# A change to a kernel

A Trainium2 kernel in Tile. Each change is traced through the code before it is run; then its result is given, and at the end why.

## The inputs

From the reference program:

~~~python
kernel_name = 'mk_adj_resnorm_d2_adj_128_08a8eb'
_drawn_inputs = setup_inputs
def setup_inputs(seed: int = 0):
    np.random.seed(seed)
    _w = jnp.asarray
    def _rec_inputs():
        import jax
        import jax.numpy as jnp
        _gk = jax.random.key(seed)
        x = -0.000929 + 1 * jax.random.normal(jax.random.fold_in(_gk, 1), (2708, 128), jnp.float32)
        _w = (1.0 + jnp.arange(2708, dtype=jnp.float32)) ** -0.5
        _w = _w / _w.mean()
        _pij = jnp.clip(0.00590842 * _w[:, None] * _w[None, :], 0.0, 1.0)
        _a = jax.random.uniform(jax.random.fold_in(_gk, 2), (2708, 2708)) < _pij
        _af = _a.astype(jnp.float32)
        adj = _af
        return x, adj
    x, adj = _rec_inputs()
    def _L0_gnn_setup():
        import jax, jax.numpy as jnp
        import numpy as np
        N, D = (8192, 128)
        EDGE_PROB = 0.005
        COS_EPS = 1e-08
        key = jax.random.key(seed)
        kx, ka = jax.random.split(key)
        x = jax.random.normal(kx, (N, D), dtype=jnp.float32)
        adj = (jax.random.uniform(ka, (N, N)) < EDGE_PROB).astype(jnp.float32)
        return {'t': jnp.float32(0.0), 'x': x, 'adj': adj, 'alpha': jnp.float32(0.5), 'beta': jnp.float32(1.0)}
    _L0_gnn_all = _L0_gnn_setup()
    _L0_gnn_in = {k: v for k, v in _L0_gnn_all.items() if k in ('t', 'alpha', 'beta', )}
    del _L0_gnn_all
    def _L1_gnn_setup():
        import jax, jax.numpy as jnp
        import numpy as np
        N_NODE = 4096
        N_FEA_IN = 128
        N_FEA_OUT = 128
        key = jax.random.key(seed)
        k_x, k_a, k_w, k_att = jax.random.split(key, 4)
        stdv_w = 1.0 / np.sqrt(N_FEA_OUT)
        stdv_a = 1.0 / np.sqrt(2 * N_FEA_OUT)
        X = jax.random.normal(k_x, (N_NODE, N_FEA_IN), dtype=jnp.float32)
        A = jax.random.uniform(k_a, (N_NODE, N_NODE), dtype=jnp.float32)
        W = jax.random.uniform(k_w, (N_FEA_IN, N_FEA_OUT), minval=-stdv_w, maxval=stdv_w, dtype=jnp.float32)
        a = jax.random.uniform(k_att, (1, 2 * N_FEA_OUT), minval=-stdv_a, maxval=stdv_a, dtype=jnp.float32)
        return {'X': X, 'A': A, 'W': W, 'a': a}
    _L1_gnn_all = _L1_gnn_setup()
    _L1_gnn_in = {k: v for k, v in _L1_gnn_all.items() if k in ('W', 'a', )}
    del _L1_gnn_all
    return {
        "x": x,
        "adj": adj,
        "L0_gnn_t": _L0_gnn_in["t"],
        "L0_gnn_alpha": _L0_gnn_in["alpha"],
        "L0_gnn_beta": _L0_gnn_in["beta"],
        "L1_gnn_W": _L1_gnn_in["W"],
        "L1_gnn_a": _L1_gnn_in["a"],
    }
def setup_inputs(seed=0):
    import zlib
    import numpy as np
    out = dict(_drawn_inputs(seed))
    spreads = {}
    factors = {}
    for name, (base, spread) in spreads.items():
        noise = np.random.default_rng([zlib.crc32(name.encode()), seed]).standard_normal(out[name].shape)
        drawn = base * np.exp(spread * noise) if base else spread * noise
        out[name] = jnp.asarray(drawn.astype(out[name].dtype))
    for name, factor in factors.items():
        out[name] = (out[name] * factor).astype(out[name].dtype)
    return out
~~~

## The kernel

This version passes the check below. Parts that the changes do not touch are left out, as marked.

~~~python
from contextlib import ExitStack
import concourse.bass as bass
import concourse.tile as tile
from concourse import mybir
from concourse.bass import ts
from concourse.masks import make_identity
from concourse._compat import with_exitstack
F32 = mybir.dt.float32
AF = mybir.ActivationFunctionType
ALU = mybir.AluOpType
AX = mybir.AxisListType
PSUM = bass.MemoryType.PSUM
P = 128
N = 2708
D = 128
NB = (N + P - 1) // P
NP = NB * P
LAST = N - (NB - 1) * P
SW = 512
NS = (N + SW - 1) // SW
LN_EPS = 1e-5
# ... lines 22 to 30 stand in the diff
KEPT = 3
LIMIT = 16.0
STEEP = 30.0
@with_exitstack
def grouped(
    ctx: ExitStack,
    tc: tile.TileContext,
    x: bass.AP,
    adj: bass.AP,
    adj_t: bass.AP,
    alpha: bass.AP,
    beta: bass.AP,
# ... lines 43 to 48 stand in the diff
    def pool(name, bufs=1, space=None, side="left", stack=ctx):
        kw = {"space": space} if space else {}
        return stack.enter_context(
            tc.tile_pool(name=name, bufs=bufs, side=side, reuse_waits="tile", **kw)
        )
    const = pool("const")
    small = pool("small", 4)
    def width(s):
        return min(SW, N - s * SW)
    def blocks(s):
        return min(SW // P, NB - s * (SW // P))
    def valid(ib):
        return LAST if ib == NB - 1 else P
    x_rows = x.rearrange("(b p) d -> p b d", p=P)
    late = pool("late", side="right")
    l0 = ExitStack()
    lps = ExitStack()
    lp = pool("lp", side="right", stack=lps)
    x_sb = lp.tile([P, NB, D], F32, name="x_sb")
    parts = ((0, 4), (4, NB))
    for b0, b1 in parts:
        nc.sync.dma_start(x_sb[:, b0:b1, :], x_rows[:, b0:b1, :])
    ident = const.tile([P, P], F32, name="ident")
    make_identity(nc, ident)
    ones = const.tile([P, P], F32, name="ones")
    nc.gpsimd.memset(ones, 1.0)
    eps = const.tile([P, 1], F32, name="eps")
    nc.gpsimd.memset(eps, LN_EPS)
    w_sb = const.tile([P, D], F32, name="w_sb")
    nc.scalar.dma_start(w_sb, w)
    a_sb = const.tile([P, 2], F32, name="a_sb")
    nc.scalar.dma_start(a_sb, a_t)
    beta_sb = const.tile([P, 1], F32, name="beta_sb")
    nc.scalar.dma_start(beta_sb, beta.to_broadcast([P, 1]))
# ... lines 83 to 85 left out
    nc.scalar.dma_start(sig, alpha.to_broadcast([P, 1]))
    nc.scalar.activation(sig, sig, AF.Exp, scale=-1.0)
    nc.vector.tensor_scalar(sig, sig, 1.0, None, ALU.add)
    nc.vector.reciprocal(sig, sig)
    wa_bc = const.tile([P, 2, P], F32, name="wa_bc")
    def counted(name, pattern, base, step, size):
        t = const.tile([P, size], F32, name=name)
# ... lines 93 to 97 left out
    col = counted("col", [[1, P]], 0, 0, P)
    bound_no = counted("bound_no", [[1, Q]], 1, 0, Q)
    node = counted("node", [[P, NB]], 0, 1, NB)
    pad = const.tile([P, NB], F32, name="pad")
    nc.vector.tensor_scalar(pad, node, N - 0.5, 1e6, ALU.is_gt, ALU.mult)
    from_n = const.tile([P, NB], F32, name="from_n")
    nc.vector.tensor_scalar(from_n, node, float(-N), None, ALU.add)
    after_node = const.tile([P, 2], F32, name="after_node")
    nc.vector.tensor_scalar(after_node, node[:, 0:2], 1.0, None, ALU.add)
    after = const.tile([P, P], F32, name="after")
    nc.gpsimd.affine_select(
        out=after, in_=ones, compare_op=ALU.is_gt, fill=0.0, base=0,
        pattern=[[1, P]], channel_multiplier=-1,
    )
    going = const.tile([P, NG, NB], F32, name="going")
    nc.gpsimd.memset(going, 1.0)
    nc.gpsimd.memset(going[:, :, 0], 0.0)
    row0, row1, rest, head = (
        const.tile([P, 1], F32, name=n) for n in ("row0", "row1", "rest", "head")
    )
    nc.vector.tensor_scalar(row0, node[:, 0:1], 0.0, None, ALU.is_equal)
# ... lines 119 to 126 stand in the diff
        at = small.tile([P, 1], F32, tag="at", name="at")
        nc.vector.tensor_scalar(
            at, node[:, 0:1], 32.0 * q + 1, 0.25, ALU.is_equal, ALU.mult
        )
        nc.vector.tensor_tensor(floor, floor, at, ALU.add)
    deg = const.tile([P, NB], F32, name="deg")
    dis = const.tile([P, NB], F32, name="dis")
    live = const.tile([P, NB], F32, name="live")
    cnt = const.tile([P, NS, 2, 2], F32, name="cnt")
    theta = const.tile([P, 2], F32, name="theta")
    ntheta = const.tile([P, 2], F32, name="ntheta")
    latest = {}
    def pinned(engine, op, *args, **kwargs):
        with ExitStack() as e:
            if engine in latest:
                e.enter_context(tc.issue_after(latest[engine].ins))
            latest[engine] = op(*args, **kwargs)
    strict = []
    def mm(op, *args, **kwargs):
        if strict:
# ... lines 147 to 152 stand in the diff
        return t.unsqueeze(1).to_broadcast([P, m, n])
    def to_rows(acc, v, nb, ps):
        t = lp.tile([P, SW], F32, tag="to_rows", name="tr_sb", bufs=2)
        if v < nb * P:
            nc.gpsimd.memset(t[:, v : nb * P], 0.0)
        nc.scalar.copy(t[:, :v], acc[:, :v])
        rows = ps.tile([P, SW // P, P], F32, tag="tp", name="tr_ps")
        for b in range(nb):
            mm(nc.tensor.transpose, rows[:, b, :], t[:, ts(b, P)], ident)
        return rows
    def layernorm_stats(h, nb):
# ... lines 164 to 178 stand in the diff
    strip_b = pool("strip_b", stack=l0)
    def load_strip(s, pl, pieces=2):
        v = width(s)
        t = pl.tile([P, NB, v if s == NS - 1 else SW], F32, tag="strip", name=f"strip{s}")
        src = adj_t[:, s * SW : s * SW + v].rearrange("(b p) i -> p b i", p=P)
        for k in range(pieces):
            h0, h1 = NB * k // pieces, NB * (k + 1) // pieces
            nc.sync.dma_start(t[:, h0:h1, :v], src[:, h0:h1, :])
        return t
    att = lp.tile([P, NB, D], F32, name="att")
    nc.vector.tensor_scalar(att, x_sb, sig, -1.0, ALU.mult, ALU.mult)
    order = (2, 3, 4, 5, 0, 1)
    strips = {}
    pss = ExitStack()
    ps_acc = pool("ps_acc", 2, PSUM, stack=pss)
    ps_tp = pool("ps_tp", 2, PSUM, stack=pss)
    with ExitStack() as es:
        pa = pool("pa", stack=es)
        pz = pool("pz", 4, stack=es)
        pn = pool("pn", 2, stack=es)
        ps_mm = pool("ps_mm", 4, PSUM, stack=es)
# ... lines 200 to 202 left out
        xn = pn.tile([P, NB, P], F32, tag="row", name="xn")
        xn_t = pa.tile([P, NP], F32, name="xn_t")
        ss = small.tile([P, NB], F32, tag="ss", name="ss", bufs=1)
        strips[order[0]] = load_strip(order[0], strip_a, 4)
        for b0, b1 in parts:
            xs, r = x_sb[:, b0:b1, :], ss[:, b0:b1]
            nc.vector.tensor_tensor(xn[:, b0:b1, :], xs, xs, ALU.mult)
            nc.vector.tensor_reduce(r, xn[:, b0:b1, :], AX.X, ALU.add)
# ... lines 211 to 216 left out
        for s in range(NS):
            nb = blocks(s)
            tp = ps_tp.tile([P, SW // P, P], F32, tag="tp", name="xn_ps")
# ... lines 220 to 231 left out
        def attended(s, acc, total):
            v, nb = width(s), blocks(s)
            sums = ps_tp.tile([P, SW // P, P], F32, tag="tp", name="sums")
# ... lines 235 to 241 left out
            rows = to_rows(acc, v, nb, ps_tp)
            for b in range(nb):
                ib = s * 4 + b
# ... lines 245 to 248 left out
        wt_ps = ps_mm.tile([P, SW], F32, tag="mm", name="wt_ps")
# ... lines 250 to 252 left out
        wa_ps = ps_mm.tile([P, SW], F32, tag="mm", name="wa_ps")
# ... lines 254 to 258 left out
        spread_ps = ps_mm.tile([P, SW], F32, tag="mm", name="spread_ps")
# ... lines 260 to 271 left out
        for b, far, op in ((0, -100.0, ALU.is_lt), (1, 100.0, ALU.is_gt)):
            edge = pa.tile([P, 1], F32, name=f"edge{b}")
            lim = 0.5 if b == 0 else Q - 1.5
# ... lines 275 to 281 left out
        for n, s in enumerate(order):
            v, nb = width(s), blocks(s)
            st = strips[s]
# ... lines 285 to 288 left out
            acc = ps_acc.tile([P, SW], F32, tag="acc", name="att_acc")
# ... lines 290 to 293 left out
            for jb in range(NB):
                sim = ps_mm.tile([P, SW], F32, tag="mm", name="sim")
# ... lines 296 to 310 left out
                nc.gpsimd.tensor_tensor(
                    total[:r, :v], total[:r, :v], p_t[:r, :v], ALU.add
# ... lines 313 to 318 left out
                if n == NS - 1 and jb == 11:
                    nc.vector.tensor_scalar(live, deg, 0.0, None, ALU.is_gt)
                    nc.vector.tensor_scalar(dis, deg, 1.0, None, ALU.max)
                    nc.scalar.activation(dis, dis, AF.Sqrt)
                    nc.vector.reciprocal(dis, dis)
                if n == NS - 1 and jb in (15, 18, 20, 21):
                    b0 = 0 if jb == 15 else scaled
                    scaled = jb + 1 if jb == NB - 1 else jb - 1
                    xs = x_sb[:, b0:scaled, :]
                    nc.vector.tensor_tensor(
                        xs, xs,
                        dis[:, b0:scaled].unsqueeze(2).to_broadcast([P, scaled - b0, D]),
                        ALU.mult,
                    )
            ended = (s, acc, total)
    es = ExitStack()
    strip_c = pool("strip_c", stack=l0)
    nat = pool("nat", 3, stack=l0)
    work2 = pool("work2", 2, stack=es)
    ps_tot = pool("ps_tot", 1, PSUM, side="right", stack=l0)
    ps_mm = pool("ps_mm2", 2, PSUM, stack=es)
    x1 = late.tile([P, NB, D], F32, name="x1")
    sc_p = late.tile([P, NB], F32, name="sc_p")
    sr_p = late.tile([P, NB], F32, name="sr_p")
    sr_b = late.tile([P, NP], F32, name="sr_b")
    low = late.tile([P, NB], F32, name="low")
# ... lines 345 to 351 stand in the diff
    early = KEPT * SW // 4
    def total_early(kb):
        a = nat.tile([P, KEPT * SW], F32, tag="nat", name="nat")
        nc.gpsimd.dma_start(a, adj_t[ts(kb, P), : KEPT * SW])
        for q in range(4):
            mm(
                nc.tensor.matmul, tot[32 * q : 32 * q + 32, 0, :early], e2_w[:, kb, :],
                a[:, q * early : (q + 1) * early],
                start=(kb == 0), stop=(kb == NB - 1),
                tile_position=(0, 32 * q), skip_group_check=True,
            )
    def total_kept(kb):
        for q in range(NS - KEPT):
            s = KEPT + q
            mm(
                nc.tensor.matmul, tot[32 * q : 32 * q + 32, 1, : width(s)], e2_w[:, kb, :],
                strips[s][:, kb, : width(s)],
                start=(kb == 0), stop=(kb == NB - 1),
                tile_position=(0, 32 * q), skip_group_check=True,
            )
# ... lines 372 to 379 stand in the diff
    others = [(total_early, kb) for kb in range(10, NB)]
    def fill(pattern):
# ... lines 382 to 387 stand in the diff
    for s in range(NS):
        v, nb = width(s), blocks(s)
        if 2 <= s + 1 < NS - 1:
            strips[s + 1] = load_strip(s + 1, homes[s + 1])
        st = strips[s]
        acc = ps_acc.tile([P, SW], F32, tag="acc", name="dif_acc")
        for jb in range(NB):
            nc.tensor.matmul(
                acc[:, :v],
                x_sb[:, jb, :],
                st[:, jb, :v],
                start=(jb == 0),
                stop=(jb == NB - 1),
            )
        if s == 0:
            attended(*ended)
        if s == NS - 1:
            strict.append(s)
        rows = to_rows(acc, v, nb, ps_tp)
# ... lines 407 to 414 stand in the diff
        for b in range(nb):
            ib = s * 4 + b
            normalized(x1[:, ib, :], h, mv, rstd, b, valid(ib))
        wide = nb * P
        if strict:
            fill("ekkk")
        tp = ps_tp.tile([P, SW // P, P], F32, tag="tp", name="x1_ps")
# ... lines 422 to 429 stand in the diff
        for k, lim, op in ((1, ntheta, ALU.is_ge), (0, theta, ALU.is_le)):
            pb = ps_mm.tile([P, SW], F32, tag="mm", name="sb_ps")
            mm(
                nc.tensor.matmul, pb[:, :wide], wa_bc[:, k, :], x1_t[:, :wide],
                start=True, stop=True,
# ... lines 435 to 456 stand in the diff
                nc.tensor.matmul, pn[:, b, :], x1_t[:, ts(b, P)], w_sb,
# ... lines 458 to 464 stand in the diff
        )
# ... lines 466 to 472 stand in the diff
    l1 = ExitStack()
    tab = pool("tab", side="right", stack=l1)
    sort = ExitStack()
    tmp = pool("tmp", side="right", stack=sort)
# ... lines 477 to 538 stand in the diff
        dve(
            "tensor_tensor_scan",
            run.rearrange("p g b -> p (g b)"), going.rearrange("p g b -> p (g b)"),
            hot.rearrange("p g b -> p (g b)"), 0.0, ALU.mult, ALU.add,
        )
        of = tab.tile([P, NG], F32, name=name + "_of")
        dve("tensor_copy", of, run[:, :, NB - 1])
        ahead = ps_x.tile([P, SW], F32, tag="ahead", name="ahead", bufs=2)
# ... lines 547 to 624 stand in the diff
    def gather_xw(g):
        nc.gpsimd.indirect_dma_start(
            out=xws[:, g, :],
            out_offset=None,
            in_=xw_d[:, :],
            in_offset=bass.IndirectOffsetOnAxis(ap=j_no[:, g : g + 1], axis=0),
# ... lines 631 to 646 stand in the diff
    tails = flow.tile([P, NG, N - TAIL], F32, name="tails")
    ps_num = pool("ps_num", 3, PSUM, stack=l1)
# ... lines 649 to 676 stand in the diff
    logs, nums = {}, {}
    def log_of(g, i0, i1):
        return tails[:, g, :] if i0 == TAIL else logs[g][:, i0:i1]
    def multiply(g, s, i0, i1):
        num = nums[g, s] = ps_num.tile([P, SW], F32, tag="num", name="num")
        mm(
            nc.tensor.matmul, num[:, : i1 - i0], wt[:, g, :], ring[g % RING][:, i0:i1],
            start=True, stop=True,
        )
    def carry(g, s, i0, i1):
        if g + 1 < NG:
            dve(
                "tensor_copy", ring[(g + 1) % RING][:2, i0:i1], nums[g, s][:2, : i1 - i0]
            )
    def log(g, s, i0, i1):
        num = nums.pop((g, s))
        pinned(
            "ACT", nc.scalar.activation, log_of(g, i0, i1), num[:, : i1 - i0], AF.Ln,
            bias=head, scale=rest,
        )
    def divide(g, i0, i1):
        t = log_of(g, i0, i1)
        dve(
            "scalar_tensor_tensor", t, sr_b[:, i0:i1], nc_s[:, g : g + 1], t,
            ALU.max, ALU.subtract,
        )
        pinned("ACT", nc.scalar.activation, t, t, AF.Exp, bias=c_s[:, g : g + 1])
    def weigh(g, s, i0, i1):
        mm(
            nc.tensor.matmul, accs[s][:, : i1 - i0], xws[:, g, :], log_of(g, i0, i1),
            start=(g == 0), stop=(g == NG - 1),
        )
    ready = []
    def some(n):
        for _ in range(min(n, len(ready))):
# ... lines 712 to 719 stand in the diff
            logs[g] = flow.tile([P, TAIL], F32, tag="q", name="q", bufs=4)
        for k, item in enumerate(work[n]):
            if n == 0 or k > 2:
# ... lines 723 to 741 stand in the diff
        for g in pair:
            divide(g, 0, half)
            divide(g, half, TAIL)
            divide(g, TAIL, N)
        for item in ahead:
            carry(*item)
        ready = [item for item in work[n] if item[1] < NS - 1]
# ... lines 749 to 758 stand in the diff
    mt = turn.tile([P, NB * P], F32, tag="t", name="mt")
    nc.gpsimd.memset(mt[:, N:], 0.0)
    for s, i0, i1 in strips_m:
        eng = nc.vector.tensor_copy if s % 2 else nc.scalar.copy
        eng(mt[:, i0:i1], accs[s][:, : i1 - i0])
    def rows_of(t, b0, n):
        rows = ps_num.tile([P, SW // P, P], F32, tag="num", name="rows")
        for b in range(n):
            nc.tensor.transpose(rows[:, b, :], t[:, ts(b, P)], ident)
        return rows
    for b0 in range(0, NB, 4):
        n = min(4, NB - b0)
        rows = rows_of(mt[:, b0 * P :], b0, n)
        nc.vector.tensor_tensor(
            m_sb[:, b0 : b0 + n, :], rows[:, :n, :], over(back[:, b0 : b0 + n], n, D), ALU.mult
        )
    lens = tab.tile([P, 2 * NG], F32, name="lens")
    nc.vector.tensor_copy(lens[:, :NG], k_of)
    nc.vector.tensor_copy(lens[:, NG:], j_of)
    lens_ps = ps_num.tile([P, SW], F32, tag="num", name="lens_ps")
    nc.tensor.matmul(lens_ps[:, : 2 * NG], ones, lens, start=True, stop=True)
    no = tab.tile([P, 4], F32, name="no")
    nc.vector.tensor_reduce(no[:, 0:1], lens_ps[:, : 2 * NG], AX.X, ALU.max)
    nc.vector.tensor_scalar(no[:, 0:1], no[:, 0:1], G + 0.5, None, ALU.is_gt)
    nc.vector.tensor_reduce(no[:, 1:2], lens_ps[:, NG : 2 * NG], AX.X, ALU.add)
    nc.vector.tensor_scalar(no[:, 1:2], no[:, 1:2], float(N), None, ALU.not_equal)
    wild = tab.tile([P, 3], F32, name="wild")
    for k, src in enumerate((sr_p, sc_p)):
        nc.vector.tensor_reduce(
            wild[:, k : k + 1], src, AX.X, ALU.max, apply_absolute_value=True
        )
    nc.vector.tensor_scalar(wild[:, 2:3], beta_sb, LIMIT / STEEP, None, ALU.mult)
# ... lines 791 to 795 left out
    no_ps = ps_num.tile([P, SW], F32, tag="num", name="no_ps")
# ... lines 797 to 805 left out
    for p0, p1 in PARTS:
# ... lines 807 to 824 left out
        nb = (w_ + P - 1) // P
        ib = p0 // P
# ... lines 827 to 829 left out
        for acc, (h0, h1) in zip(hacc, hs):
            nc.scalar.copy(ht[:, h0:h1], acc[:, : h1 - h0])
        hh = hp.tile([P, 8, D], F32, tag="hh", name="hh")
        for b0 in range(0, nb, 4):
            n = min(4, nb - b0)
            rows = rows_of(ht[:, b0 * P :], b0, n)
# ... lines 836 to 838 left out
        mv, rstd = layernorm_stats(hh, nb)
# ... lines 840 to 861 left out
):
    nc = tc.nc
    const = ctx.enter_context(tc.tile_pool(name="const", bufs=1))
    work = ctx.enter_context(tc.tile_pool(name="work", bufs=2))
    small = ctx.enter_context(tc.tile_pool(name="small", bufs=4))
    strip_a = ctx.enter_context(tc.tile_pool(name="strip_a", bufs=1))
    ps_mm = ctx.enter_context(tc.tile_pool(name="ps_mm", bufs=3, space=PSUM))
    ps_acc = ctx.enter_context(tc.tile_pool(name="ps_acc", bufs=2, space=PSUM))
    ps_tp = ctx.enter_context(tc.tile_pool(name="ps_tp", bufs=3, space=PSUM))
    def width(s):
        return min(SW, N - s * SW)
# ... lines 873 to 876 left out
    ident = const.tile([P, P], F32, name="ident")
# ... lines 878 to 888 left out
    nc.scalar.activation(sig, sig, AF.Exp, scale=-1.0)
# ... lines 890 to 893 left out
    att = const.tile([P, NB, D], F32, tag="att_den", name="att", bufs=2)
    deg = const.tile([P, NB], F32, name="deg")
    dis = const.tile([P, NB], F32, name="dis")
# ... lines 897 to 918 left out
        rows = ps_tp.tile([P, SW // P, P], F32, tag="tp", name="tr_ps")
# ... lines 920 to 923 left out
        mv = small.tile([P, SW // P, 2], F32, tag="mv", name="mv")
        for b in range(nb):
            st = small.tile([P, 6], F32, tag="st", name="st")
            nc.vector.bn_stats(st, h[:, b, :])
            nc.vector.bn_aggr(mv[:, b, :], st)
        rstd = small.tile([P, SW // P], F32, tag="rstd", name="rstd")
# ... lines 930 to 934 left out
    with tc.tile_pool(name="pa", bufs=1) as pa, tc.tile_pool(
        name="pz", bufs=3
    ) as pz, tc.tile_pool(name="pt", bufs=2) as pt:
# ... lines 938 to 950 left out
            tp = ps_tp.tile([P, SW // P, P], F32, tag="tp", name="xn_ps")
# ... lines 952 to 970 left out
                    sim = ps_mm.tile([P, SW], F32, tag="mm", name="sim")
# ... lines 972 to 989 left out
                    tp = ps_tp.tile([P, SW // P, P], F32, tag="tp", name="p_ps")
# ... lines 991 to 999 left out
            acc = ps_acc.tile([P, SW], F32, tag="acc", name="att_acc")
# ... lines 1001 to 1027 left out
    late = ctx.enter_context(tc.tile_pool(name="late", bufs=1))
    work2 = ctx.enter_context(tc.tile_pool(name="work2", bufs=2))
    x1 = late.tile([P, NB, D], F32, name="x1")
    xw = late.tile([P, NB, D], F32, name="xw")
    sc_p = late.tile([P, NB], F32, name="sc_p")
    sr_p = late.tile([P, NB], F32, name="sr_p")
# ... lines 1034 to 1039 left out
    for s in range(NS):
        v, nb = width(s), blocks(s)
        st = strip(s)
        acc = ps_acc.tile([P, SW], F32, tag="acc", name="dif_acc")
# ... lines 1044 to 1051 left out
        rows = to_rows(acc, v, nb)
# ... lines 1053 to 1059 left out
        mv, rstd = layernorm_stats(h, nb)
# ... lines 1061 to 1067 left out
        wide = nb * P
        tp = ps_tp.tile([P, SW // P, P], F32, tag="tp", name="x1_ps")
        for b in range(nb):
            nc.tensor.transpose(tp[:, b, :], x1[:, s * 4 + b, :], ident)
        x1_t = work2.tile([P, SW], F32, tag="x1_t", name="x1_t")
# ... lines 1073 to 1075 left out
        pw = ps_mm.tile([P, SW], F32, tag="mm", name="xwt_ps")
# ... lines 1077 to 1079 left out
        pn = ps_mm.tile([P, SW // P, D], F32, tag="mm", name="xw_ps")
# ... lines 1081 to 1085 left out
        pp = ps_mm.tile([P, SW // P, 2], F32, tag="mm", name="s_ps")
# ... lines 1087 to 1090 left out
        for k, dst in ((0, sc_p), (1, sr_p)):
            for b in range(nb):
                ib = s * 4 + b
                r = valid(ib)
                nc.vector.tensor_copy(dst[:r, ib : ib + 1], pp[:r, b, k : k + 1])
        for k, dst in ((0, sc_b), (1, sr_b)):
            pb = ps_mm.tile([P, SW], F32, tag="mm", name="sb_ps")
# ... lines 1098 to 1136 left out
    def weigh(s, jb, r):
        v, nb = width(s), blocks(s)
        if jb == 0:
            accs[s] = ps_acc.tile([P, SW], F32, tag="acc", name="m_acc")
        nc.tensor.matmul(
            accs[s][:, :v], xw[:, jb, :], r, start=(jb == 0), stop=(jb == NB - 1)
        )
        if jb == NB - 1:
            rows = to_rows(accs.pop(s), v, nb)
            nc.vector.tensor_copy(m_sb[:, s * 4 : s * 4 + nb, :], rows[:, :nb, :])
    den = den_columns(0)
    waiting = None
    for n, (s, jb) in enumerate(units):
        st = strip(s)
# ... lines 1151 to 1153 left out
        num = ps_mm.tile([P, SW], F32, tag="mm", name="num")
# ... lines 1155 to 1164 left out
        if waiting is not None:
            weigh(*waiting)
        waiting = (s, jb, ratio(num, s, jb))
    weigh(*waiting)
    for s in range(NS):
        v, nb = width(s), blocks(s)
        st = strip(s)
        acc = ps_acc.tile([P, SW], F32, tag="acc", name="h_acc")
# ... lines 1173 to 1180 left out
        rows = to_rows(acc, v, nb)
# ... lines 1182 to 1185 left out
        mv, rstd = layernorm_stats(h, nb)
        for b in range(nb):
            nc.vector.tensor_scalar(
                h[:, b, :], h[:, b, :], mv[:, b, 0:1], rstd[:, b : b + 1],
                ALU.subtract, ALU.mult,
# ... lines 1191 to 1197 left out
        if v > full * P:
            nc.scalar.dma_start(out[s * SW + full * P : N, :], h[: v - full * P, full, :])
def kernel(x, adj, L0_gnn_t, L0_gnn_alpha, L0_gnn_beta, L1_gnn_W, L1_gnn_a):
# ... lines 1201 to 1203 left out
    def padded(a):
        a = np.asarray(a)
        return np.concatenate([a, np.zeros((NP - N, a.shape[1]), a.dtype)], axis=0)
    arrays = {
        "in_x": padded(x),
        "in_adj": padded(adj),
        "in_adj_t": padded(np.asarray(adj).T),
        "in_alpha": np.asarray(L0_gnn_alpha).reshape(1, 1),
        "in_beta": np.asarray(L0_gnn_beta).reshape(1, 1),
        "in_w": np.ascontiguousarray(L1_gnn_W),
        "in_a_t": np.ascontiguousarray(np.asarray(L1_gnn_a).reshape(2, D).T),
    }
    nc = bacc.Bacc("TRN2", target_bir_lowering=False, num_devices=1)
    args = [
        nc.dram_tensor(n, a.shape, mybir.dt.from_np(a.dtype), kind="ExternalInput").ap()
# ... lines 1219 to 1227 stand in the diff
    return r.results[0]["out_0"]
~~~

## The check

Each version is built for the chip and then run in the instruction-level simulator with its race detector on. The run must end, and the outputs must be finite and agree with the reference within bounds. A version can fail by a data race, a semaphore race, a deadlock, NaN or inf, wrong values, a read of memory that it has not written, or a refusal by the build. The simulator fills memory that was never written with NaN and refuses most reads of bytes that still belong to an earlier tile. Tile gives a tile its slot at its first write; tiles of one tag take their slots in the order in which the code first writes them, while other ready work may be reordered; a deadlock over slots is found when the kernel is built.

## Change 1, to the kernel above

~~~diff
--- before.py
+++ after.py
@@ -22,9 +22,8 @@
 LEAK = 0.01
 FAR = -1e30
 G = 126
-NG = 25
+NG = 24
 Q = 256
-BASE = 4096
 RING = 5
 TAIL = (NS - 1) * SW
 PARTS = ((0, 1024), (1024, 2048), (2048, TAIL), (TAIL, N))
@@ -43,6 +42,7 @@
     w: bass.AP,
     a_t: bass.AP,
     xw_d: bass.AP,
+    g_d: bass.AP,
     out: bass.AP,
 ):
     nc = tc.nc
@@ -119,8 +119,8 @@
     nc.vector.tensor_scalar(row1, node[:, 0:1], 1.0, None, ALU.is_equal)
     nc.vector.tensor_scalar(rest, node[:, 0:1], 1.5, None, ALU.is_gt)
     nc.vector.tensor_scalar(head, node[:, 0:1], 1.5, None, ALU.is_lt)
-    no_row = const.tile([P, 1], F32, name="no_row")
-    nc.vector.tensor_scalar(no_row, head, float(BASE), float(N), ALU.mult, ALU.add)
+    four = const.tile([P, 32], F32, name="four")
+    nc.vector.tensor_reduce(four, ident.rearrange("p (q g) -> p g q", q=4), AX.X, ALU.add)
     floor = const.tile([P, 1], F32, name="floor")
     nc.vector.tensor_scalar(floor, node[:, 0:1], 1.0, 0.25, ALU.is_equal, ALU.mult)
     for q in range(1, 4):
@@ -147,6 +147,11 @@
             pinned("PE", op, *args, **kwargs)
         else:
             op(*args, **kwargs)
+    def dve(op, *args, **kwargs):
+        if strict:
+            pinned("DVE", getattr(nc.vector, op), *args, **kwargs)
+        else:
+            getattr(nc.vector, op)(*args, **kwargs)
     def over(t, m, n):
         return t.unsqueeze(2).to_broadcast([P, m, n])
     def along(t, m, n):
@@ -164,15 +169,15 @@
         mv = small.tile([P, 8, 2], F32, tag="mv", name="mv")
         for b in range(nb):
             st = small.tile([P, 6], F32, tag="st", name="st")
-            nc.vector.bn_stats(st, h[:, b, :])
-            nc.vector.bn_aggr(mv[:, b, :], st)
+            dve("bn_stats", st, h[:, b, :])
+            dve("bn_aggr", mv[:, b, :], st)
         rstd = small.tile([P, 8], F32, tag="rstd", name="rstd")
         nc.scalar.activation(rstd[:, :nb], mv[:, :nb, 1], AF.Sqrt, bias=eps)
-        nc.vector.reciprocal(rstd[:, :nb], rstd[:, :nb])
+        dve("reciprocal", rstd[:, :nb], rstd[:, :nb])
         return mv, rstd
     def normalized(dst, h, mv, rstd, b, r=P):
-        nc.vector.tensor_scalar(
-            dst[:r], h[:r, b, :], mv[:r, b, 0:1], rstd[:r, b : b + 1],
+        dve(
+            "tensor_scalar", dst[:r], h[:r, b, :], mv[:r, b, 0:1], rstd[:r, b : b + 1],
             ALU.subtract, ALU.mult,
         )
     strip_a = pool("strip_a", stack=l0)
@@ -345,7 +350,6 @@
     e2_p = late.tile([P, NB], F32, name="e2_p")
     e2_w = late.tile([P, NB, 32], F32, name="e2_w")
     ct = late.tile([P, 4], F32, name="ct")
-    diag = late.tile([P, 4, P], F32, name="diag")
     nc.gpsimd.memset(e2_w, 0.0)
     nc.gpsimd.memset(x1[:, NB - 1, :], 0.0)
     tot = ps_tot.tile([P, 2, SW], F32, name="tot")
@@ -372,8 +376,8 @@
     def tally(s, src, lim, op, k):
         for h in range(2):
             junk = work2.tile([P, SW], F32, tag="junk", name="junk")
-            nc.vector.tensor_scalar(
-                junk[:, : width(s)], src[:, : width(s)], lim[:, h : h + 1], 0.0, op,
+            dve(
+                "tensor_scalar", junk[:, : width(s)], src[:, : width(s)], lim[:, h : h + 1], 0.0, op,
                 ALU.add, accum_out=cnt[:, s, k, h : h + 1],
             )
     kept = [(total_kept, kb) for kb in range(NB)]
@@ -382,6 +386,30 @@
         for c in pattern:
             f, kb = (kept if c == "k" else others).pop(0)
             f(kb)
+    nxt_b = late.tile([P, Q], F32, name="nxt_b")
+    def spread_out(t, n):
+        ps = ps_acc.tile([P, SW], F32, tag="acc", name="spread_ps")
+        for c in range(n):
+            mm(
+                nc.tensor.matmul, ps[:, ts(c, P)], t[:, c : c + 1].to_broadcast([P, P]),
+                ident, start=True, stop=True,
+            )
+        return ps
+    def reached(ct_ps):
+        nxt = small.tile([P, 2], F32, tag="nxt", name="nxt")
+        for h in range(2):
+            more = work2.tile([P, SW], F32, tag="junk", name="more")[:, :Q]
+            dve("tensor_scalar", more, ct_ps[:, :Q], ct[:, h : h + 1], None, ALU.subtract)
+            dve(
+                "scalar_tensor_tensor", more, ct_ps[:, Q:], ct[:, 2 + h : 3 + h], more,
+                ALU.subtract, ALU.max,
+            )
+            fits = work2.tile([P, SW], F32, tag="junk", name="fits")[:, :Q]
+            dve(
+                "tensor_scalar", fits, more, G + 0.5, 0.0, ALU.is_lt, ALU.add,
+                accum_out=nxt[:, h : h + 1],
+            )
+        return nxt
     strips = {0: strips[0], 1: strips[1]}
     homes = {2: strip_a, 3: strip_b, 4: strip_a, 5: strip_c}
     strips[5] = load_strip(5, strip_c, 1)
@@ -407,8 +435,8 @@
         h = work2.tile([P, SW // P, D], F32, tag="h", name="h")
         for b in range(nb):
             ib = s * 4 + b
-            nc.vector.scalar_tensor_tensor(
-                h[:, b, :], rows[:, b, :], dis[:, ib : ib + 1], att[:, ib, :],
+            dve(
+                "scalar_tensor_tensor", h[:, b, :], rows[:, b, :], dis[:, ib : ib + 1], att[:, ib, :],
                 ALU.mult, ALU.add,
             )
         mv, rstd = layernorm_stats(h, nb)
@@ -422,8 +450,8 @@
         for b in range(nb):
             mm(nc.tensor.transpose, tp[:, b, :], x1[:, s * 4 + b, :], ident)
         x1_t = work2.tile([P, SW], F32, tag="x1_t", name="x1_t")
-        nc.vector.tensor_copy(
-            x1_t[:, :wide], tp[:, :nb, :].rearrange("p b i -> p (b i)")
+        dve(
+            "tensor_copy", x1_t[:, :wide], tp[:, :nb, :].rearrange("p b i -> p (b i)")
         )
         cols = slice(s * SW, s * SW + wide)
         pbs = []
@@ -435,22 +463,27 @@
             )
             tally(s, pb, lim, op, k)
             pbs.append(pb)
-        if s == NS - 1:
-            nc.vector.tensor_reduce(ct, cnt.rearrange("p s k h -> p (k h) s"), AX.X, ALU.add)
-            nc.vector.tensor_tensor(diag, along(ident, 4, P), over(ct, 4, P), ALU.mult)
+        if strict:
+            dve("tensor_reduce", ct, cnt.rearrange("p s k h -> p (k h) s"), AX.X, ALU.add)
+            fill("k")
+            ct_ps = spread_out(ct, 4)
+            fill("k")
         nc.scalar.activation(sr_b[:, cols], pbs[0][:, :wide], AF.Copy, scale=1.0 - LEAK)
         for pb, dst in zip(pbs, (sr_p, sc_p)):
             for b in range(nb):
                 ib = s * 4 + b
                 junk = work2.tile([P, P], F32, tag="picked", name="picked", bufs=2)
-                nc.vector.scalar_tensor_tensor(
-                    junk, pb[:, ts(b, P)], 1.0, ident, ALU.mult, ALU.mult,
-                    accum_out=dst[:, ib : ib + 1],
+                dve(
+                    "scalar_tensor_tensor", junk, pb[:, ts(b, P)], 1.0, ident, ALU.mult,
+                    ALU.mult, accum_out=dst[:, ib : ib + 1],
                 )
         mine = slice(s * 4, s * 4 + nb)
-        nc.vector.tensor_scalar(low[:, mine], sr_p[:, mine], LIMIT, -LIMIT, ALU.min, ALU.max)
+        dve("tensor_scalar", low[:, mine], sr_p[:, mine], LIMIT, -LIMIT, ALU.min, ALU.max)
         nc.scalar.activation(e2_p[:, mine], low[:, mine], AF.Exp, scale=LEAK)
         nc.gpsimd.tensor_copy(e2_w[:, mine, 1], e2_p[:, mine])
+        if strict:
+            nxt = reached(ct_ps)
+            nxt_ps = spread_out(nxt, 2)
         pn = ps_mm.tile([P, SW // P, D], F32, tag="mm", name="xw_ps")
         for b in range(nb):
             mm(
@@ -458,7 +491,11 @@
                 start=True, stop=True,
             )
         xw = work2.tile([P, SW // P, D], F32, tag="xw", name="xw")
-        nc.vector.tensor_copy(xw[:, :nb, :], pn[:, :nb, :])
+        if strict:
+            nc.scalar.copy(xw[:, :nb, :], pn[:, :nb, :])
+            dve("tensor_copy", nxt_b, nxt_ps[:, :Q])
+        else:
+            nc.vector.tensor_copy(xw[:, :nb, :], pn[:, :nb, :])
         nc.scalar.dma_start(
             xw_d[s * SW : s * SW + wide, :].rearrange("(b p) d -> p b d", p=P),
             xw[:, :nb, :],
@@ -466,7 +503,7 @@
         if s in (3, 4):
             for kb in range(5 * s - 15, 5 * s - 10):
                 total_early(kb)
-    fill("ek")
+    fill("kekkekkekkekkk")
     es.close()
     pss.close()
     lps.close()
@@ -477,62 +514,44 @@
     ps_x = pool("ps_x", 2, PSUM, stack=sort)
     e1_p = tab.tile([P, NB], F32, name="e1_p")
     nc.scalar.activation(e1_p, low, AF.Exp)
-    ct_ps = ps_x.tile([P, SW], F32, tag="x", name="ct_ps")
-    mm(
-        nc.tensor.matmul, ct_ps, ones, diag.rearrange("p a b -> p (a b)"),
-        start=True, stop=True,
-    )
-    fill("kekk")
-    nxt = tmp.tile([P, 2], F32, name="nxt")
-    for h in range(2):
-        more = tmp.tile([P, Q], F32, tag="more", name="more")
-        nc.vector.tensor_scalar(
-            more, ct_ps[:, :Q], ct[:, h : h + 1], None, ALU.subtract
-        )
-        nc.vector.scalar_tensor_tensor(
-            more, ct_ps[:, Q:], ct[:, 2 + h : 3 + h], more, ALU.subtract, ALU.max
-        )
-        fits = tmp.tile([P, Q], F32, tag="fits", name="fits")
-        nc.vector.tensor_scalar(
-            fits, more, G + 0.5, 0.0, ALU.is_lt, ALU.add, accum_out=nxt[:, h : h + 1]
-        )
-    diag2 = tmp.tile([P, 2, P], F32, name="diag2")
-    nc.vector.tensor_tensor(diag2, along(ident, 2, P), over(nxt, 2, P), ALU.mult)
-    nxt_ps = ps_x.tile([P, SW], F32, tag="x", name="nxt_ps")
-    mm(
-        nc.tensor.matmul, nxt_ps[:, :Q], ones, diag2.rearrange("p a b -> p (a b)"),
-        start=True, stop=True,
-    )
-    fill("kkekkekkekkekk")
-    nxt_b = tmp.tile([P, Q], F32, name="nxt_b")
-    nc.vector.tensor_copy(nxt_b, nxt_ps[:, :Q])
+    vk = tmp.tile([P, NB], F32, name="vk")
+    dve("scalar_tensor_tensor", vk, sr_p, -1.0, pad, ALU.mult, ALU.add)
+    vj = tmp.tile([P, NB], F32, name="vj")
+    dve("tensor_tensor", vj, sc_p, pad, ALU.add)
+    back = tab.tile([P, NB], F32, name="back")
+    dve("tensor_tensor", back, live, e2_p, ALU.mult)
+    ons = {"k": (3, None), "j": (2, None)}
+    for name, (m, _) in ons.items():
+        t = tmp.tile([P, m, NB, 32], F32, name=name + "_ons")
+        nc.gpsimd.memset(t[:, :, :, NG:], 0.0)
+        ons[name] = t
     ends = tmp.tile([P, NG], F32, name="ends")
-    nc.vector.tensor_copy(ends[:, 0:1], nxt_b[:, 0:1])
+    dve("tensor_copy", ends[:, 0:1], nxt_b[:, 0:1])
     for g in range(1, NG):
         junk = tmp.tile([P, Q], F32, tag="more", name="junk")
-        nc.vector.scalar_tensor_tensor(
-            junk, bound_no, ends[:, g - 1 : g], nxt_b, ALU.is_equal, ALU.mult,
-            accum_out=ends[:, g : g + 1],
+        dve(
+            "scalar_tensor_tensor", junk, bound_no, ends[:, g - 1 : g], nxt_b,
+            ALU.is_equal, ALU.mult, accum_out=ends[:, g : g + 1],
         )
     thr_ps = ps_x.tile([P, SW], F32, tag="x", name="thr_ps")
     for h in range(2):
         hit = tmp.tile([P, NG], F32, tag=f"hit{h}", name="hit")
-        nc.vector.tensor_scalar(
-            hit, ends, after_node[:, h : h + 1], theta[:, h : h + 1],
+        dve(
+            "tensor_scalar", hit, ends, after_node[:, h : h + 1], theta[:, h : h + 1],
             ALU.is_equal, ALU.mult,
         )
         mm(
             nc.tensor.matmul, thr_ps[:, :NG], ones, hit, start=(h == 0), stop=(h == 1)
         )
-    fill("kekk")
+    fill("kkk")
     thr = tmp.tile([P, NG + 1], F32, name="thr")
     nc.gpsimd.memset(thr[:, 0:1], -1e9)
-    nc.vector.tensor_copy(thr[:, 1:], thr_ps[:, :NG])
-    def dve(op, *args, **kwargs):
-        pinned("DVE", getattr(nc.vector, op), *args, **kwargs)
-    def grouped_by(name, v):
-        gt = tmp.tile([P, NG + 1, NB], F32, tag="gt", name="gt")
+    dve("tensor_copy", thr[:, 1:], thr_ps[:, :NG])
+    def beyond(name, v):
+        gt = tmp.tile([P, NG + 1, NB], F32, name=name + "_gt")
         dve("tensor_tensor", gt, along(v, NG + 1, NB), over(thr, NG + 1, NB), ALU.is_gt)
+        return gt
+    def grouped_by(name, gt):
         hot = tmp.tile([P, NG, NB], F32, name=name + "_hot")
         dve("tensor_tensor", hot, gt[:, :NG, :], gt[:, 1:, :], ALU.subtract)
         run = tmp.tile([P, NG, NB], F32, name=name + "_run")
@@ -547,78 +566,80 @@
         mm(nc.tensor.matmul, ahead[:, :NG], after, of, start=True, stop=True)
         return hot, run, ahead, of
     def placed(name, hot, run, ahead):
+        dve(
+            "tensor_tensor", ons[name][:, 0, :, :NG], hot.rearrange("p g b -> p b g"),
+            over(from_n, NB, NG), ALU.mult,
+        )
         dve("tensor_tensor", run, run, over(ahead[:, :NG], NG, NB), ALU.add)
         dve("tensor_tensor", run, run, hot, ALU.mult)
         at = tmp.tile([P, NB], F32, name=name + "_at")
         dve("tensor_reduce", at, run.rearrange("p g b -> p b g"), AX.X, ALU.add)
         dve("tensor_scalar", at, at, 1.0, None, ALU.add)
-        onp = tmp.tile([P, NB, P], F32, name=name + "_onp")
-        dve("tensor_tensor", onp, over(at, NB, P), along(col, NB, P), ALU.is_equal)
-        return onp
-    def by_group(name, hot, values):
-        ons = tmp.tile([P, len(values), NG, NB], F32, name=name + "_ons")
-        for k, val in enumerate(values):
-            dve("tensor_tensor", ons[:, k, :, :], hot, along(val, NG, NB), ALU.mult)
-        return ons
-    def table(onp, ons, m):
-        ps = ps_x.tile([P, SW], F32, tag="x", name="tab_ps")
-        o = ps[:, : m * NG].rearrange("p (m n) -> p m n", n=NG)
+        halves = []
+        for b0, b1 in ((0, 12), (12, NB)):
+            onp = tmp.tile([P, b1 - b0, P], F32, tag=f"onp{b0}", name=f"{name}_onp{b0}")
+            dve(
+                "tensor_tensor", onp, over(at[:, b0:b1], b1 - b0, P),
+                along(col, b1 - b0, P), ALU.is_equal,
+            )
+            halves += [onp[:, b, :] for b in range(b1 - b0)]
+        return halves
+    def valued(name, k, hot, val):
         for b in range(NB):
+            nc.scalar.activation(
+                ons[name][:, k, b, :NG], hot[:, :, b], AF.Identity, scale=val[:, b : b + 1]
+            )
+    tables = {
+        name: (
+            ps_x.tile([P, SW], F32, tag="x", name=name + "_tps"),
+            tmp.tile([P, 3, P], F32, name=name + "_t"),
+            ps_x.tile([P, SW], F32, tag="sel", name=name + "_sel", bufs=2),
+        )
+        for name in "kj"
+    }
+    def table(name, onp, v0, v1, p0=0):
+        ps, t, sel = tables[name]
+        for v in range(v0, v1):
+            for b in range(NB):
+                q = b % 4
+                mm(
+                    nc.tensor.matmul, ps[32 * q : 32 * q + 32, ts(v, P)],
+                    ons[name][:, v, b, :], onp[b], start=(b < 4), stop=(b + 4 >= NB),
+                    tile_position=(0, 32 * q), skip_group_check=True,
+                )
+        nc.scalar.copy(
+            t[:, v0:v1, :].rearrange("p v n -> p (v n)"), ps[:, v0 * P : v1 * P]
+        )
+        for v in range(v0, v1):
             mm(
-                nc.tensor.matmul, o, onp[:, b, :], ons[:, :, :, b],
-                start=(b == 0), stop=(b == NB - 1),
-            )
-        return o
-    def rows_of_table(name, o, m, none):
-        got = tab.tile([P, m, NG], F32, name=name)
-        dve("tensor_copy", got, o)
+                nc.tensor.matmul, sel[: P - p0, ts(v, NG)], t[:, v, p0:], four[:, :NG],
+                start=True, stop=True,
+            )
+        return sel[:, : 3 * NG].rearrange("p (v n) -> p v n", n=NG)
+    def rows_of_table(name, o, n):
         idx = tab.tile([P, NG], mybir.dt.uint32, name=name + "_no")
-        dve("tensor_scalar", idx, got[:, 0, :], none, None, ALU.add)
-        return got, idx
-    vk = tmp.tile([P, NB], F32, name="vk")
-    nc.vector.scalar_tensor_tensor(vk, sr_p, -1.0, pad, ALU.mult, ALU.add)
-    vj = tmp.tile([P, NB], F32, name="vj")
-    nc.vector.tensor_tensor(vj, sc_p, pad, ALU.add)
-    k_hot, k_run, k_ahead, k_of = grouped_by("k", vk)
-    fill("ekk")
-    j_hot, j_run, j_ahead, j_of = grouped_by("j", vj)
-    k_ons = by_group("k", k_hot, [from_n, e1_p, e2_p])
+        dve("tensor_scalar", idx[:n], o[:n, 0, :], float(N), None, ALU.add)
+        return idx
+    k_gt = beyond("k", vk)
+    k_hot, k_run, k_ahead, k_of = grouped_by("k", k_gt)
+    valued("k", 1, k_hot, e1_p)
+    valued("k", 2, k_hot, e2_p)
+    fill("ekkekkee")
+    j_gt = beyond("j", vj)
     k_onp = placed("k", k_hot, k_run, k_ahead)
+    k_tab = table("k", k_onp, 0, 1, P - G)
+    j_hot, j_run, j_ahead, j_of = grouped_by("j", j_gt)
+    k_no = rows_of_table("k", k_tab, G)
+    valued("j", 1, j_hot, sc_p)
+    table("k", k_onp, 1, 3)
     fill("eee")
-    k_tab = table(k_onp, k_ons, 3)
-    j_ons = by_group("j", j_hot, [from_n, sc_p])
-    j_onp = placed("j", j_hot, j_run, j_ahead)
-    j_tab = table(j_onp, j_ons, 2)
-    kt, k_no = rows_of_table("kt", k_tab, 3, no_row)
-    e1_s, e2_s = kt[:, 1, :], kt[:, 2, :]
-    dve("tensor_scalar", e1_s, e1_s, row0, None, ALU.add)
-    dve("tensor_scalar", e2_s, e2_s, row1, None, ALU.subtract)
-    assert not kept and not others
-    back = tab.tile([P, NB], F32, name="back")
-    nc.vector.tensor_tensor(back, live, e2_p, ALU.mult)
-    l0.close()
-    main = ExitStack()
-    ring_p = pool("ring", stack=l1)
-    ring = [ring_p.tile([P, N], F32, name=f"ring{k}") for k in range(RING)]
-    xws = ring_p.tile([P, NG, D], F32, name="xws")
-    for q in range(4):
-        dve(
-            "tensor_scalar", ring[0][:2, q * early : (q + 1) * early],
-            tot[32 * q : 32 * q + 2, 0, :early], floor[32 * q : 32 * q + 2], None, ALU.max,
-        )
-    for q in range(NS - KEPT):
-        s = KEPT + q
-        dve(
-            "tensor_scalar", ring[0][:2, s * SW : s * SW + width(s)],
-            tot[32 * q : 32 * q + 2, 1, : width(s)], floor[32 * q : 32 * q + 2], None,
-            ALU.max,
-        )
+    assert not kept and not others, (len(kept), len(others))
     def gather(g):
         nc.gpsimd.indirect_dma_start(
-            out=ring[g % RING],
+            out=ring[g % RING][P - G :, :],
             out_offset=None,
             in_=adj_t[:, :],
-            in_offset=bass.IndirectOffsetOnAxis(ap=k_no[:, g : g + 1], axis=0),
+            in_offset=bass.IndirectOffsetOnAxis(ap=k_no[:G, g : g + 1], axis=0),
             bounds_check=NP - 1,
             oob_is_err=False,
         )
@@ -631,16 +652,53 @@
             bounds_check=NP - 1,
             oob_is_err=False,
         )
-    for g in (*range(1, RING - 1), 0):
+    j_onp = placed("j", j_hot, j_run, j_ahead)
+    carried = tmp.tile([P, 2, SW], F32, name="carried")
+    for r0, r1, k, c in ((0, P, 0, early), (0, 64, 1, SW), (64, 96, 1, width(NS - 1))):
+        dve(
+            "tensor_scalar", carried[r0:r1, k, :c], tot[r0:r1, k, :c], floor[r0:r1], None,
+            ALU.max,
+        )
+    l0.close()
+    main = ExitStack()
+    ring_p = pool("ring", stack=l1)
+    xws = ring_p.tile([P, NG, D], F32, name="xws")
+    ring = [ring_p.tile([P, N], F32, name=f"ring{k}") for k in range(RING)]
+    for q in range(4):
+        nc.sync.dma_start(
+            ring[0][:2, q * early : (q + 1) * early],
+            carried[32 * q : 32 * q + 2, 0, :early],
+        )
+    for q in range(NS - KEPT):
+        s = KEPT + q
+        nc.sync.dma_start(
+            ring[0][:2, s * SW : s * SW + width(s)],
+            carried[32 * q : 32 * q + 2, 1, : width(s)],
+        )
+    for g in range(RING):
         gather(g)
-    jt, j_no = rows_of_table("jt", j_tab, 2, float(N))
+    kt = tab.tile([P, 2, NG], F32, name="kt")
+    dve("tensor_scalar", kt[:, 0, :], k_tab[:, 1, :], row0, None, ALU.add)
+    dve("tensor_scalar", kt[:, 1, :], k_tab[:, 2, :], row1, None, ALU.subtract)
+    e1_s, e2_s = kt[:, 0, :], kt[:, 1, :]
+    j_tab = table("j", j_onp, 0, 2)
     c_s = tab.tile([P, NG], F32, name="c_s")
-    dve("tensor_scalar", c_s, jt[:, 1, :], LIMIT, -LIMIT, ALU.min, ALU.max)
+    dve("tensor_scalar", c_s, j_tab[:, 1, :], LIMIT, -LIMIT, ALU.min, ALU.max)
     dve("tensor_scalar", c_s, c_s, 1.0 - LEAK, None, ALU.mult)
     g_s = tab.tile([P, NG], F32, name="g_s")
     nc.scalar.activation(g_s, c_s, AF.Exp)
+    j_no = rows_of_table("j", j_tab, P)
     nc_s = tab.tile([P, NG], F32, name="nc_s")
     dve("tensor_scalar", nc_s, c_s, -1.0, None, ALU.mult)
+    g_ps = ps_x.tile([P, SW], F32, tag="ahead", name="g_ps", bufs=2)
+    mm(
+        nc.tensor.matmul, g_ps[:NG, :P], four[:, :NG], tables["j"][1][:, 1, :],
+        start=True, stop=True,
+    )
+    g_r = tmp.tile([P, P], F32, name="g_r")
+    dve("tensor_scalar", g_r[:NG], g_ps[:NG, :P], LIMIT, -LIMIT, ALU.min, ALU.max)
+    nc.scalar.activation(g_r[:NG], g_r[:NG], AF.Exp, scale=1.0 - LEAK)
+    nc.scalar.dma_start(g_d, g_r[:NG, 2:])
     sort.close()
     flow = pool("flow", stack=main)
     m_p = pool("m_p", side="right", stack=l1)
@@ -649,28 +707,29 @@
     ps_m = pool("ps_m", 5, PSUM, stack=l1)
     m_sb = m_p.tile([P, NB, D], F32, name="m_sb")
     wt = m_p.tile([P, NG, P], F32, name="wt")
+    g_b = m_p.tile([P, NG, G], F32, name="g_b")
+    def weights(gs, g0, src):
+        for g in gs:
+            dve(
+                "tensor_scalar", wt[:, g, 2:], src[:, g - g0, :], e1_s[:, g : g + 1],
+                e2_s[:, g : g + 1], ALU.mult, ALU.subtract,
+            )
+        rows = wt[:, gs[0] : gs[-1] + 1, 2:]
+        dve("tensor_scalar", rows, rows, 0.0, None, ALU.max)
+    gb_ps = ps_num.tile([P, SW], F32, tag="num", name="gb")
+    gb = gb_ps[:, : 4 * G].rearrange("p (a b) -> p a b", b=G)
+    for g in range(4):
+        mm(
+            nc.tensor.matmul, gb[:, g, :], g_s[:, g : g + 1].to_broadcast([P, P]),
+            ident[:, 2:], start=True, stop=True,
+        )
     dve("tensor_copy", wt[:, :, 0], e1_s)
     dve("tensor_scalar", wt[:, :, 1], e2_s, -1.0, None, ALU.mult)
-    def weights(g0):
-        n = min(4, NG - g0)
-        dg = flow.tile([P, 4, G], F32, tag="dg", name="dg")
-        dve(
-            "tensor_tensor", dg[:, :n, :], along(ident[:, 2:], n, G),
-            over(g_s[:, g0 : g0 + n], n, G), ALU.mult,
-        )
-        gb_ps = ps_num.tile([P, SW], F32, tag="num", name="gb")
-        gb = gb_ps[:, : n * G].rearrange("p (a b) -> p a b", b=G)
-        mm(
-            nc.tensor.matmul, gb_ps[:, : n * G], ones,
-            dg[:, :n, :].rearrange("p a b -> p (a b)"), start=True, stop=True,
-        )
-        for g in range(g0, g0 + n):
-            dve(
-                "tensor_scalar", wt[:, g, 2:], gb[:, g - g0, :], e1_s[:, g : g + 1],
-                e2_s[:, g : g + 1], ALU.mult, ALU.subtract,
-            )
-        rows = wt[:, g0 : g0 + n, 2:]
-        dve("tensor_scalar", rows, rows, 0.0, None, ALU.max)
+    weights(range(1), 0, gb)
+    weights(range(1, 4), 0, gb)
+    nc.scalar.dma_start(
+        g_b[:, 4:, :], g_d[4:, :].unsqueeze(0).to_broadcast([P, NG - 4, G])
+    )
     strips_m = [(s, s * SW, s * SW + width(s)) for s in range(NS)]
     accs = [ps_m.tile([P, SW], F32, tag="m", name="m_acc") for _ in range(NS - 1)]
     half = 3 * SW
@@ -712,8 +771,7 @@
             weigh(*ready.pop(0))
     gather_xw(0)
     gather_xw(1)
-    weights(0)
-    pairs = [range(g, min(NG, g + 2)) for g in range(0, NG, 2)]
+    pairs = [range(1)] + [range(g, min(NG, g + 2)) for g in range(1, NG, 2)]
     work = [[(g, *m) for g in pair for m in strips_m] for pair in pairs]
     for n, pair in enumerate(pairs):
         for g in pair:
@@ -723,19 +781,17 @@
                 multiply(*item)
                 carry(*item)
             log(*item)
-            if k == 5:
-                if n % 2 == 0 and 2 * n + 4 < NG:
-                    weights(2 * n + 4)
-                else:
-                    some(1)
-            if k == 9:
+            if k in (5, 9):
                 some(1)
             if item[1] == NS - 1:
-                if item[0] + RING - 1 < NG:
-                    gather(item[0] + RING - 1)
+                if item[0] + RING < NG:
+                    gather(item[0] + RING)
                 if item[0] + 2 < NG:
                     gather_xw(item[0] + 2)
         ahead = work[n + 1][:3] if n + 1 < len(work) else []
+        new = [item[0] for item in work[n + 1][::NS] if item[0] > 3] if ahead else []
+        if new:
+            weights(new, 0, g_b)
         for item in ahead:
             multiply(*item)
         some(len(ready))
@@ -749,10 +805,9 @@
         if ahead:
             some(4)
     accs.append(ps_num.tile([P, SW], F32, tag="num", name="m_tail"))
-    for g in range(NG - 1):
+    some(len(ready))
+    for g in range(NG):
         weigh(g, *strips_m[-1])
-    some(len(ready))
-    weigh(NG - 1, *strips_m[-1])
     strict.clear()
     main.close()
     turn = pool("turn", stack=l1)
@@ -1219,9 +1274,10 @@
         for n, a in arrays.items()
     ]
     xw_d = nc.dram_tensor("xw_d", (NP, D), F32, kind="Internal").ap()
+    g_d = nc.dram_tensor("g_d", (NG, G), F32, kind="Internal").ap()
     out = nc.dram_tensor("out_0", (N, D), F32, kind="ExternalOutput").ap()
     with tile.TileContext(nc) as tc:
-        bad = grouped(tc, *args, xw_d, out)
+        bad = grouped(tc, *args, xw_d, g_d, out)
         with tc.If(bad > 0):
             general(tc, *args, out)
     r = run_bass_kernel_spmd(nc, [arrays], core_ids=[0])
~~~

### Trace

1. Hunks in order.
 - `NG` 25→24, `BASE` gone; new DRAM argument `g_d`.
 - `no_row` replaced by const `four` [128,32].
 - `dve` moves up and pins only under `strict`; layer-norm, `tally` and strip work go through it.
 - `diag` goes; `spread_out`, `reached`, `nxt_b` (late) arrive, using tags `acc`, `junk`, `nxt`.
 - Fill patterns change.
 - `beyond`, `placed`, `valued`, `tables`, `table`, `rows_of_table` are new or rewritten; new PSUM tag `sel`; `onp` tags shared by k and j.
 - `gather` writes rows 2..127 only; `carried` feeds `ring[0][:2]` by DMA; `l0.close()` comes earlier.
 - `g_r`→`g_d`→`g_b`; `weights` takes a source; pairs, gather distance and tail weighing change.

2. `four`: view `p (q g) -> p g q` summed over q gives four[p,g]=1 where p%32==g. `ident` is made before it. Legal on VectorE, SBUF to SBUF.

3. Fill budget. `kept` holds 22, `others` 12 (kb 10..21). Uses: "ekkk" e1 k3; two "k" make k5; "kekkekkekkekkk" has e4 k10, so e5 k15; "kkk" k18; "ekkekkee" e4 k4, so e9 k22; "eee" e12. Nothing pops from an empty list and the assert holds. `e2_w` blocks 20 and 21 are written in strip 5 before their matmuls.

4. `spread_out`: stationary `t[:, c:c+1].to_broadcast([P, P])`, moving `ident`; out[m,n]=sum_p t[p,c]·ident[p,n]=t[n,c], the same as ones times the diagonal. Four outputs fill 512 columns, one bank. Each has `start=True`; the Trainium skill states that first_mm clears bits over the bank, not data, and none of these adds later, so the earlier columns survive. A stationary step of zero stays inside its partition; the Trainium skill lists no rule against it for fp32, a small residual uncertainty.

5. Do the `acc` slots suffice? Two slots: strip 5's acc and strip 4's. `ct_ps` takes strip 4's slot, already read. `nxt_ps` takes strip 5's, released by the copy in `to_rows`. `ct_ps` keeps its own until `reached` ends. Closed.

6. `reached`: `more` and `fits` rotate through two `junk` slots. At h=1 `more` reuses the slot of h=0's `more`, last read by h=0's `fits`, earlier in DVE order. `ct_ps[:, Q:]` is the only PSUM tensor input of the `scalar_tensor_tensor`. Column order k,h matches `ct[:, h]` and `ct[:, 2 + h]`.

7. Can the DVE and PE pins make a cycle in strip 5? PE: transposes, `pb` pair, spread of `ct`, spread of `nxt`, `pn`. DVE: tallies, `ct`, picks, `reached`, `nxt_b`. `pn` needs a `mm` slot, freed by the tally, the picks and the ACT read of `sr_b`, all of which precede without needing `pn`. No back edge.

8. Sort-stage PSUM: `ps_tot` 2 banks; `ps_x` x 2, ahead 2, sel 2. That is 8 of 8. Tag `x` is first written in the order thr, k, j; j needs thr, copied long before. `ahead`: k, j, then `g_ps`, which needs k's, last read by `placed("k")`. Fits.

9. `table`. b=0..3 start quadrants 0..3; b=18..21 stop quadrants 2,3,0,1, so each quadrant has one group per v. v=2's start clears bits of finished v=1 only. `ons` is 32 wide: columns 0..23 come from `placed` or `valued`, 24..31 from the gpsimd memset. All four quadrants of `ps` are written before `nc.scalar.copy`. Then sel[n,g] sums t[32q+g,v,n] over q: correct.

10. Row offset. `at`+1 puts members at 2..127. With p0=2, `k_tab[:126,0]` holds rows 2..127 at partitions 0..125; `k_no[:G]` feeds `ring[...][2:]`, so partition 2+i gets k_no[i]. Empty places give 0+N=2708, a zero row of the padded `adj_t`. v=1,2 use p0=0, so `kt` rows align with the ring. `j_no` covers all 128 and its empties hit row 2708 of `xw_d`, inside the padded last strip's store.

11. Shared `onp` tags. `placed("j")` overwrites k's halves; the last k reader, `table("k", k_onp, 1, 3)`, stands earlier on PE. That table waits on ACT `valued` and on DVE `k_no` (same `sel` bank); `k_no` precedes `placed("j")` on DVE. PE's j `ahead` matmul precedes too, fed by `grouped_by("j")`. No cycle.

12. `carried`. early=384. Rows 0..127 of bank 0 are written by four 32-row tiles. Bank 1: rows 0..63 width 512 (s=3,4), 64..95 width 148 (s=5). The reads match exactly. The DMAs take rows 32q and 32q+1 over the same widths and cover ring[0] columns 0..1535 and 1536..2707. `tot` is read before `l0.close()`.

13. Ring rotation. `gather(g+5)` follows the multiply of g's last strip and goes to the same ring index; rows 0..1 come from `carry`, a different range. First trip: gathers 0..4. Last: g=18 issues 23. Every row is written before its multiply, and Tile orders the write after the read.

14. `g_d`: `g_ps[:24,:128]` is four-transpose times j's v=1 table, i.e. c by group; clip, then Exp with scale 1-LEAK equals `g_s`. The store is [24,126]; the load takes rows 4..23 broadcast to 128 partitions. Is that DRAM read ordered after the store? The Trainium skill says two DMAs on one queue are not ordered without a completion wait. Tile adds the waits from tracked accesses, and `g_d` is an AP of a declared DRAM tensor just as `xw_d` is, whose store and indirect load also rely on that. It closes on Tile's dependency tracking.

15. `weights`: groups 0..3 from PSUM `gb` (504 columns, one bank), 4..23 from `g_b`. Pairs: [0],[1,2],[3,4],…,[23]. At n=1 `new`=[4]; at n=10, [21,22]; at n=11, [23]. `work[n+1][::NS]` yields one item per group, and `weights(new, 0, g_b)` precedes `multiply` of those groups. Columns 0 and 1 are set once.

16. Tail: the first `some(len(ready))` drains group 23's five strips with stop at g=23, then `m_tail` runs g=0..23 in its own bank. Strip accumulators start with g=0.

17. SBUF. Sort stage in `tmp`: onp −11264, diag2, nxt_b and fits −3072; ons +3080, gt +2112, `_t` +3072, carried +4096, g_r +512: a decrease. `late` loses 2048 and gains 1024. Flow stage: const about 7900, small about 1000, late about 27000, tab about 1300, ring 66528, m_p 35648, flow 55168: about 194000 against about 212,800. Fits.

18. Does NG=24 suffice? 24·126=3024≥2708, but greedy thresholds may need more; then the j count differs from N and `bad` should select `general`. The flag's combination is in left-out lines.

19. No fault follows from the printed lines. The riskiest new access is the `g_b` load of `g_d`, closed by Tile's tracking of the store on that DRAM tensor; next is the shared `onp`, closed by `table("k", k_onp, 1, 3)` standing before `placed("j")`. The forecast is a pass.

Verdict before the run: it passes the check (chance of passing: 77 in 100).

### Result

The version passed the check.

## Why change 1 passed

A near version read memory that it had not written, or went out of bounds:

~~~text
RuntimeError: Attempt to read data for sbuf tensor g_b_2764 (id: 593) accessed memory that's potentially conflicting with
  - j_onp12_2640 (line 580, id: 576)
~~~

From that version to this one:

~~~diff
--- before.py
+++ after.py
@@ -790,6 +790,7 @@
                     gather_xw(item[0] + 2)
         ahead = work[n + 1][:3] if n + 1 < len(work) else []
-        if ahead and pairs[n + 1][-1] > 3:
-            weights(pairs[n + 1], 0, g_b)
+        new = [item[0] for item in work[n + 1][::NS] if item[0] > 3] if ahead else []
+        if new:
+            weights(new, 0, g_b)
         for item in ahead:
             multiply(*item)
~~~

The weak place is row 3 of `g_b`. The only write to `g_b` is `nc.scalar.dma_start(g_b[:, 4:, :], ...)`, so rows 0 to 3 of it are never written; groups 0 to 3 take their factors from the PSUM tile through `weights(range(1), 0, gb)` and `weights(range(1, 4), 0, gb)`.

The pairs are [0], [1,2], [3,4], ..., [23], so one pair straddles that boundary. At n=1 the line `new = [item[0] for item in work[n + 1][::NS] if item[0] > 3] if ahead else []` keeps only group 4. Each group has `NS` = 6 items, so the stride yields each group once. Later pairs lie wholly above 3, where the load supplies every row.

The near version tested only `pairs[n + 1][-1] > 3` and passed the whole pair [3,4], so `src[:, g - g0, :]` read row 3. Its message reports a read of `g_b` conflicting with `j_onp12`, a tile of the closed `tmp` pool. The message does not print the row, but the two versions differ only in dropping group 3 from the reads of `g_b`, so the refused read is that of row 3. The deciding rule is the check's: most reads of bytes that still belong to an earlier tile are refused, this one among them.

The trace in hindsight. The forecast was right. Step 15 decided it: it lists groups 0 to 3 from `gb`, 4 to 23 from `g_b`, and `new`=[4] at n=1, which is the boundary the near version crossed. Step 19 ranks the order of the `g_d` store and load as riskiest instead; the near run shows the row boundary was the sharper edge. The result settles, for the simulator, step 4's doubt about the zero-step stationary operand and step 14's reliance on tracked order through `g_d`; neither is settled for the chip. Step 18 rested on left-out lines: how `bad` is combined is not printed, and whether 24 groups suffice for other inputs is not run.

To carry over. When a tile is loaded only from some row onward and the remaining rows are served from another source, run the loop for the group or pair that straddles the boundary and check that the selection is made per row, not by the last member.
